# A change to a kernel

A Trainium2 kernel in raw Bass. Each change is traced through the code before it is run; then its result is given, and at the end why.

## The inputs

From the reference program:

~~~python
kernel_name = 'mk_gnn_resnorm_d1_gnn_r64_a62aba'
_drawn_inputs = setup_inputs
def setup_inputs(seed: int=0):
    np.random.seed(seed)
    _w = jnp.asarray
    def _rec_inputs():
        import jax
        import jax.numpy as jnp
        _gk = jax.random.key(seed)
        x = -0.0003713 + 1 * jax.random.normal(jax.random.fold_in(_gk, 1), (100000, 128), jnp.float32)
        src = jax.random.randint(jax.random.fold_in(_gk, 2), (50000,), 0, 100000, jnp.int32)
        dst = jnp.minimum((100000 * jax.random.uniform(jax.random.fold_in(_gk, 3), (50000,)) ** 2.0).astype(jnp.int32), 99999)
        _o = jnp.argsort(dst, stable=True)
        src = src[_o]
        dst = dst[_o]
        edge_attr_64 = 0.000155561 + 1.00019 * jax.random.normal(jax.random.fold_in(_gk, 11), (50000, 64), jnp.float32)
        return (x, src, dst, edge_attr_64)
    x, src, dst, edge_attr_64 = _rec_inputs()
    def _L0_gnn_setup():
        import jax, jax.numpy as jnp
        import numpy as np
        N, E, D, ED = (100000, 9375, 128, 64)
        RMS_EPS = 1.1920929e-07
        DEG_POWER = 0.5
        key = jax.random.key(seed)
        ks = jax.random.split(key, 12)
        s = 0.05
        return {'x': jax.random.normal(ks[0], (N, D), jnp.float32), 'edge_index': jax.random.randint(ks[1], (2, E), 0, N, jnp.int32), 'edge_attr': jax.random.normal(ks[2], (E, ED), jnp.float32), 'W1n': jax.random.normal(ks[3], (D, D), jnp.float32) * s, 'b1n': jnp.zeros((D,), jnp.float32), 'W2n': jax.random.normal(ks[4], (D, D), jnp.float32) * s, 'b2n': jnp.zeros((D,), jnp.float32), 'W1e': jax.random.normal(ks[5], (ED, D), jnp.float32) * s, 'b1e': jnp.zeros((D,), jnp.float32), 'W2e': jax.random.normal(ks[6], (D, D), jnp.float32) * s, 'b2e': jnp.zeros((D,), jnp.float32), 'gin_eps': jnp.float32(0.0), 'rms_w': jnp.ones((D,), jnp.float32)}
    _L0_gnn_all = _L0_gnn_setup()
    _L0_gnn_in = {k: v for k, v in _L0_gnn_all.items() if k in ('W1n', 'b1n', 'W2n', 'b2n', 'W1e', 'b1e', 'W2e', 'b2e', 'gin_eps', 'rms_w')}
    del _L0_gnn_all
    return {'x': x, 'src': src, 'dst': dst, 'edge_attr_64': edge_attr_64, 'L0_gnn_W1n': _L0_gnn_in['W1n'], 'L0_gnn_b1n': _L0_gnn_in['b1n'], 'L0_gnn_W2n': _L0_gnn_in['W2n'], 'L0_gnn_b2n': _L0_gnn_in['b2n'], 'L0_gnn_W1e': _L0_gnn_in['W1e'], 'L0_gnn_b1e': _L0_gnn_in['b1e'], 'L0_gnn_W2e': _L0_gnn_in['W2e'], 'L0_gnn_b2e': _L0_gnn_in['b2e'], 'L0_gnn_gin_eps': _L0_gnn_in['gin_eps'], 'L0_gnn_rms_w': _L0_gnn_in['rms_w']}
def setup_inputs(seed=0):
    import zlib
    import numpy as np
    out = dict(_drawn_inputs(seed))
    spreads = {'L0_gnn_b1n': (0.0, 0.413),
     'L0_gnn_b2n': (0.0, 0.1),
     'L0_gnn_b1e': (0.0, 2.0),
     'L0_gnn_b2e': (0.0, 2.0),
     'L0_gnn_rms_w': (1.0, 0.2)}
    factors = {'edge_attr_64': 6.833, 'L0_gnn_W1e': 6.826, 'L0_gnn_W2e': 5.415}
    for name, (base, spread) in spreads.items():
        noise = np.random.default_rng([zlib.crc32(name.encode()), seed]).standard_normal(out[name].shape)
        drawn = base * np.exp(spread * noise) if base else spread * noise
        out[name] = jnp.asarray(drawn.astype(out[name].dtype))
    for name, factor in factors.items():
        out[name] = (out[name] * factor).astype(out[name].dtype)
    return out
~~~

## The kernel

This version passes the check below. Parts that the changes do not touch are left out, as marked.

~~~python
import concourse.bass as bass
from concourse import mybir
from contextlib import ExitStack
class Count:
    def __init__(self, i, per, base):
        self.i, self.per, self.base = i, per, base
    def __add__(self, k):
        return Count(self.i, self.per, self.base + k)
    def __sub__(self, k):
        return Count(self.i, self.per, self.base - k)
    def __mul__(self, k):
        return Count(self.i, self.per * k, self.base * k)
    def __floordiv__(self, k):
        assert self.per % k == 0
        return Count(self.i, self.per // k, self.base // k)
    def value(self):
        return self.i * self.per + self.base
def build(nc, x, src, dst, edge_attr, W1n, b1n, W2n, b2n, W1e, b1e, W2e, b2e, gin_eps, rms_w, out):
    f32 = mybir.dt.float32
    bf16 = mybir.dt.bfloat16
    f16 = mybir.dt.float16
    i32 = mybir.dt.int32
    ALU = mybir.AluOpType
    ACT = mybir.ActivationFunctionType
    AXIS = mybir.AxisListType
    P = 128
    N, D = x.shape
    E, ED = edge_attr.shape
    RMS_EPS = 1.1920929e-07
    EPS_FLOOR = 1e-12
    LN_EPS = 1e-05
    TB = 4
    W = TB * P
    G, GB = 7, 14
    GT = GB * TB
    BATCHES = G * GB
    T = BATCHES * TB
    PAD = T * P - E
    PAD_P, PAD_K = PAD // GT, PAD % GT
    assert 0 < PAD < GT * P and PAD_K > 0 and PAD_P + 1 <= 16
    NO_NODE = 2 * N
    XS, XF = 40, 8
    SR = 4
    EB, ER = 2, 4
    LB = 4
    DR = 4
    TEMPS = 8
    SKIP = 1000000.0
    BIG = 65536.0
    RB = 4 * TB
    RELOADS = -(-T // RB)
    PAIR, JOIN_LAG = 2, 10
    JOINS = [(q + 1) * PAIR * GB + JOIN_LAG for q in range((G - 1) // PAIR)]
    assert (G - 1) % PAIR == 0 and JOINS[-1] < BATCHES - 1
    LOWS = 4
    HIGH = -(-N // P)
    NODES_N = -(-N // (LOWS * P))
    PADDED = LOWS * NODES_N
    DIGIT = 2048
    HEAVY = E // DIGIT
    PICK = NODES_N + HEAVY
    SPARE = NODES_N - P
    assert 0 < SPARE <= P and HIGH <= PADDED
    assert E < 65504 and (N + P) * 2 < 2 ** 24
    BN = 16
    ROWS = P * BN
    SPB = BN // TB
    BLOCKS = -(-N // ROWS)
    STEPS = SPB * BLOCKS
    STARTS = [max(N - ROWS * (i + 1), 0) for i in range(BLOCKS)]
    LAST_P = STARTS[-2] // BN
    assert STARTS[-2] % BN == 0 and 96 < LAST_P < P
    XR, AR = 4, 4
    RR, ZR = 4, 16
    OUT_LAG = 6
    OR = 4
    SPLIT = BLOCKS - 4
    LONE, ROUND = 34, SPB * XR
    BOTH = LONE + 5 * ROUND
    SA, SF = BOTH - 7, BOTH - 18
    agg_d = nc.dram_tensor("agg_scratch", (N + P, D), f32)
    agg_rows = agg_d[:, :]
    low_d = nc.dram_tensor("src_low_scratch", (T * P,), f16)
    ends_d = nc.dram_tensor("ends_scratch", (3 * G * P,), f32)
    sums_d = nc.dram_tensor("sums_scratch", (BATCHES * P, TB * D), f32)
    with ExitStack() as ctx:
        def sb(name, shape, dt=f32):
            return ctx.enter_context(nc.sbuf_tensor(name, shape, dt))
        def sem(name):
            return ctx.enter_context(nc.semaphore(name))
        def sems(name, n):
            return [sem(f"{name}{i}") for i in range(n)]
        ident = sb("ident", [P, P])
        iota_i = sb("iota_i", [P, HIGH], i32)
        iota_h = sb("iota_h", [P, HIGH], f16)
        ones_b = sb("ones_b", [P, P], bf16)
        w1e = sb("w1e", [ED, D])
        w2e = sb("w2e", [D, D])
        w1n = sb("w1n", [D, D])
        w2n = sb("w2n", [D, D])
        b1e_c = sb("b1e_c", [D, 1])
        b1n_c = sb("b1n_c", [D, 1])
# ... lines 103 to 121 left out
        def sb(name, shape, dt=f32):
            return counting.enter_context(nc.sbuf_tensor(name, shape, dt))
# ... lines 124 to 130 left out
        def sb(name, shape, dt=f32):
            return ctx.enter_context(nc.sbuf_tensor(name, shape, dt))
        reload = sb("reload", [P, 2, RB, D])
        scaled = sb("scaled", [P, SR, TB, D])
        joined = sb("joined", [P, G, D])
        tails = sb("tails", [P, G - 1, D])
        persistent, early = ctx, ctx.enter_context(ExitStack())
        def sb(name, shape, dt=f32):
            return early.enter_context(nc.sbuf_tensor(name, shape, dt))
# ... lines 140 to 168 left out
        same = sb("same", [P, G, P])
# ... lines 170 to 176 left out
        outer = sb("outer", [P, 2, G])
        fin_no_i = sb("fin_no_i", [P, 1], i32)
        fin_no = sb("fin_no", [P, 1])
        fin_len = sb("fin_len", [P, G])
        fin_dd = sb("fin_dd", [P, G])
# ... lines 182 to 184 left out
        def groups(a):
            return a.rearrange("p (r k) -> p r k", r=G)
        temps = [xs[:, XS - TEMPS + k, :, :].rearrange("p j d -> p (j d)")[:, 0:T] for k in range(TEMPS)]
        gidx, far, sca_f, eqn, new, fst, start, left = temps
        digits = early.enter_context(ExitStack())
        def sb(name, shape, dt=f32):
            return digits.enter_context(nc.sbuf_tensor(name, shape, dt))
# ... lines 192 to 197 left out
        def sb(name, shape, dt=f32):
            return setting.enter_context(nc.sbuf_tensor(name, shape, dt))
# ... lines 200 to 202 left out
        def sb(name, shape, dt=f32):
            return early.enter_context(nc.sbuf_tensor(name, shape, dt))
# ... lines 205 to 211 left out
        def sb(name, shape, dt=f32):
            return persistent.enter_context(nc.sbuf_tensor(name, shape, dt))
        on = sb("on", [P, OR, BN, D])
# ... lines 215 to 235 left out
        ps = [ctx.enter_context(nc.psum_tensor(f"bank{i}", [P, 512], f32)) for i in range(8)]
# ... lines 237 to 243 left out
        bias_in = sem("bias_in")
        consts = sem("consts")
        ident_s = sem("ident_s")
        step_set = sem("step_set")
# ... lines 248 to 251 left out
        iota_set = sem("iota_set")
        dst_set = sem("dst_set")
        dst_cols = sem("dst_cols")
        src_parts = sem("src_parts")
        src_cols = sem("src_cols")
        low_turned = sem("low_turned")
        low_ready = sem("low_ready")
        low_out = sem("low_out")
        high_hot = sem("high_hot")
        steps_ready = sem("steps_ready")
        counted = sem("counted")
        cnt_ready = sem("cnt_ready")
        cnt_parted = sem("cnt_parted")
        above_ready = sem("above_ready")
        above_turned = sem("above_turned")
        above_copied = sem("above_copied")
        heavy_found = sem("heavy_found")
        heavy_ranked = sem("heavy_ranked")
        heavy_slots = sem("heavy_slots")
        heavy_summed = sem("heavy_summed")
        table_ready = sem("table_ready")
        ends_ready = sem("ends_ready")
        ends_turned = sem("ends_turned")
        ends_taken = sem("ends_taken")
        ends_out = sem("ends_out")
        rows_in = sem("rows_in")
        lengths_ready = sem("lengths_ready")
        dd_ready = sem("dd_ready")
        dd_scaled = sem("dd_scaled")
        lists_ready = sem("lists_ready")
        waits_ready = sem("waits_ready")
        ea_in = sems("ea_in", ER)
        xs_in = sems("xs_in", XF)
        lowq_in = sems("lowq_in", 2)
        picks_ready = sem("picks_ready")
        first_counted = sem("first_counted")
        second_counted = sem("second_counted")
        first_picked = sem("first_picked")
        deg_picked = sem("deg_picked")
        deg_floored = sem("deg_floored")
        deg_ready = sem("deg_ready")
        ds_ready = sem("ds_ready")
        eaT_done = sem("eaT_done")
# ... lines 295 to 303 left out
        reloaded = sems("reloaded", 2)
        scattered = sems("scattered", 2)
        tails_in = sems("tails_in", len(JOINS))
        fin_summed = sem("fin_summed")
# ... lines 308 to 335 left out
        on_main = sem("on_main")
        on_act = sem("on_act")
        on_late = sem("on_late")
        block = ctx.enter_context(nc.Block())
        def at(n):
            return n.value() if isinstance(n, Count) else n
        def need(eng, s, value):
            assert not isinstance(value, Count) or value.base > 0
            if not (isinstance(value, int) and value <= 0):
                eng.wait_ge(s, at(value))
        def run(eng, first, rounds, unroll, step):
            with eng.Fori(0, rounds) as i:
                for u in range(first, first + unroll):
                    step(Count(i, unroll, u), u)
            return first + rounds * unroll
        def apart(eng, passed):
            eng.sem_inc(passed, 1)
        def live(n, total):
            return not isinstance(n, int) or 0 <= n < total
        def column(a, t):
            return a[:, bass.ds(at(t), 1)]
        CONSTS = 9
        ZERO_FIRST, ZERO_MORE, ZERO_THEN = 8, 14, 20
        ZERO_AHEAD = len(agg_zeroed)
        ZERO_BLOCKS = N // ROWS
        ZERO_DMAS = ZERO_BLOCKS + 2
        ZERO_REST = (N + P - ZERO_BLOCKS * ROWS) // BN
        assert (N + P - ZERO_BLOCKS * ROWS) % BN == 0 and 112 < ZERO_REST < P
        SRC_REST, DST_LOADS, WEIGHTS = G - 2 + 3, G - 2 + 6, 8
        COUNTS = (0, 1, 6, 7)
        FIN_LAG = 6
        def of_edge(r, p=0, k=0):
            return (G - 1 - r) * GT * P - PAD + p * GT + k
        def runs_of(edges, at_edge, rows, n):
            return bass.AP(edges.tensor, at_edge, [[GT, rows], [1, n]])
        def stores(s, batches):
            return 16 * len(range(s, batches, SR))
        def scatters(q):
            return sum(t % GT < GT - 1 for k in range(q % 2, q, 2) for t in range(k * RB, min((k + 1) * RB, T)))
        def in_group_order(a, i):
            return a[STARTS[i]:STARTS[i] + ROWS, :].rearrange("(p c) d -> p c d", p=P)
        def late(B):
            return isinstance(B, int) and B >= BLOCKS - 2
        def scaled_steps(n, u, lag, near):
            if not isinstance(n, int) or n < STEPS + 4:
                return [(n - lag, u - lag)] if live(n - lag, STEPS) else []
            def reached(i):
                return min(STEPS + 4 - lag + 2 * (i - STEPS - 4), i - near)
            return [(m, m) for m in range(reached(n), min(reached(n + 1), STEPS))]
        def act_tiles(m, w):
            B = m // SPB
            return (2, 3) if w < SF or isinstance(B, int) and (SPLIT <= B < BLOCKS - 2 or B == BLOCKS - 1) else (3,)
        def main_tiles(m, w):
            B = m // SPB
            return (0, 1) if w < SF or isinstance(B, int) and B >= SPLIT else (0, 1, 2)
        def late_tiles(B):
            return (2,) if B == BLOCKS - 2 else (0, 1)
        MAIN = STEPS - SPB
        def place(m, u):
            B, w = m // SPB, u // SPB
            return B, w % XR, (w + 1) % AR, u % SPB * TB
        def store_step(eng, k):
            B, o, c = BLOCKS - 1, (BLOCKS - 1) % OR, k * TB
            eng.wait_ge(on_late, SPB + k + 1)
            eng.wait_ge(on_act, B * SPB + k + 1)
            rows = out[0:STARTS[-2], :].rearrange("(p c) d -> p c d", c=BN)
            eng.dma_start(rows[0:96, c:c + TB, :], on[0:96, o, c:c + TB, :]).then_inc(out_sent[o], 16)
            eng.dma_start(rows[96:LAST_P, c:c + TB, :], on[96:LAST_P, o, c:c + TB, :]).then_inc(out_sent[o], 16)
        @block.sync
        def _(sp):
# ... lines 406 to 413 left out
            sp.dma_start(last_i[:, :], bass.AP(dst.tensor, GT * P - PAD - 1, [[1, 1], [GT * P, G]]),
                         allow_slow_non_contiguous=True).then_inc(last_in, 16)
            sp.wait_ge(zero_set, 1)
            def zero(first, last):
                for k in range(first, min(last, ZERO_BLOCKS)):
                    need(sp, agg_zeroed[k % ZERO_AHEAD], 16 * (k // ZERO_AHEAD))
                    sp.dma_start(agg_d[k * ROWS:(k + 1) * ROWS, :].rearrange("(p c) d -> p c d", p=P),
                                 zeros[:, :, :]).then_inc(agg_zeroed[k % ZERO_AHEAD], 16)
            zero(0, 2)
# ... lines 423 to 440 left out
            def row_loads(q):
                n = min(LB, BATCHES - q * LB) * W
                need(sp, picks_ready, (q - 1) * LB)
                sp.dma_start(lowq[:, q % 2, 0:n],
                             low_d[q * LB * W:q * LB * W + n].rearrange("(o c) -> o c", o=1).partition_broadcast(P)
                             ).then_inc(lowq_in[q % 2], 16)
            def edge_loads(c):
                s, r, k, n = c % ER, c * EB // GB, c * EB * TB % GT, EB * TB * ED
                def rows(lo, hi, skip):
                    sp.dma_start(ea[lo:hi, s, skip:, :].rearrange("p t d -> p (t d)"),
                                 bass.AP(edge_attr.tensor, of_edge(r, lo, k + skip) * ED,
                                         [[GT * ED, hi - lo], [1, n - skip * ED]])).then_inc(ea_in[s], 16)
                need(sp, eaT_done, (c - ER + 1) * EB)
                if r < G - 1:
                    rows(0, P, 0)
                else:
                    assert PAD_K == EB * TB
                    rows(PAD_P + (k == 0), P, 0)
            sp.wait_ge(low_out, 16)
# ... lines 460 to 463 left out
            zero(ZERO_THEN, ZERO_BLOCKS)
            rest = agg_d[ZERO_BLOCKS * ROWS:N + P, :]
            sp.dma_start(rest[0:112 * BN, :].rearrange("(p c) d -> p c d", p=112), zeros[0:112, :, :]
                         ).then_inc(agg_zeroed[ZERO_BLOCKS % ZERO_AHEAD], 16)
            sp.dma_start(rest[112 * BN:ZERO_REST * BN, :], zeros[0:(ZERO_REST - 112) * BN, 0, :]
                         ).then_inc(agg_zeroed[(ZERO_BLOCKS + 1) % ZERO_AHEAD], 16)
            def tail_loads(q):
                for s in range(SR):
                    sp.wait_ge(stored[s], stores(s, (q + 1) * PAIR * GB))
                sp.dma_start(tails[:, q * PAIR:(q + 1) * PAIR, :],
                             bass.AP(sums_d, (((q * PAIR + 1) * GB - 1) * P * TB + TB - 1) * D,
                                     [[TB * D, P], [GB * P * TB * D, PAIR], [1, D]])).then_inc(tails_in[q], 16)
# ... lines 476 to 481 left out
            def load_x(i):
                need(sp, z_ready, (i - XR + 1) * SPB)
                sp.dma_start(xn[:, i % XR, :, :], in_group_order(x, i)).then_inc(xn_in[i % XR], 16)
            def load_sums(i):
                joins = sp.value_load(waits_i[0:1, i:i + 1], min_val=16, max_val=16 * G)
                need(sp, cT_done, (i - AR + 1) * SPB)
                sp.wait_ge(fin_added, joins)
                sp.dma_start(ag[:, (i + 1) % AR, :, :], in_group_order(agg_d, i)).then_inc(ag_in[(i + 1) % AR], 16)
            sp.wait_ge(waits_ready, 1)
            sp.wait_ge(msg_ready, XS + XS)
# ... lines 492 to 507 left out
                elif C >= 0:
                    sp.wait_ge(on_main, (C + 1) * SPB)
                    sp.wait_ge(on_act, (C + 1) * SPB)
                    if late(C):
                        sp.wait_ge(on_late, SPB)
                    sp.dma_start(in_group_order(out, C), on[:, o, :, :]).then_inc(out_sent[o], 16)
            for o in range(OR):
                blocks = len(range(o, BLOCKS, OR))
                sp.wait_ge(out_sent[o], 16 * (blocks + (2 * SPB - 1) * int((BLOCKS - 1) % OR == o)))
        @block.gpsimd
        def _(pool):
            pool.memset(src_x[:, (G - 1) * GT:T], 0).then_inc(src_padded, 1)
            pool.memset(ident[:, :], 0.0).then_inc(consts, 1)
            pool.memset(low_m[:, :], 1.0).then_inc(consts, 1)
            pool.memset(up_m[:, :], 1.0).then_inc(consts, 1)
            pool.iota(iota_i[:, :], pattern=[[1, HIGH]], base=0, channel_multiplier=0).then_inc(consts, 1)
            pool.wait_ge(consts, 3)
            pool.affine_select(out=ident[:, :], in_=ident[:, :], compare_op=ALU.not_equal, fill=1.0, base=0,
                               pattern=[[-1, P]], channel_multiplier=1).then_inc(ident_s, 1)
            pool.iota(gidx_i[:, :, :], pattern=[[-GT * P, G], [1, GT]], base=(G - 1) * GT * P + 1,
                      channel_multiplier=GT).then_inc(consts, 1)
            pool.wait_ge(src_first, 16)
            COUNT_LEAD, MIX_LEAD = 16, 3
            def gather(b):
                if b == XS - TEMPS:
                    pool.wait_ge(lists_ready, 1)
                if b < XS - TEMPS:
                    need(pool, counted, min(BATCHES, b * TB - COUNT_LEAD))
                elif b < XS:
                    need(pool, m_done, b - (XS - TEMPS) - MIX_LEAD)
                else:
                    pool.wait_ge(msg_ready, b - XS + 1)
                if b * TB == GT:
                    pool.wait_ge(src_rest, 16 * SRC_REST)
                need(pool, xs_in[b % XF], b // XF * 16 * TB)
                for j in range(TB):
                    t = b * TB + j
                    pool.indirect_dma_start(out=xs[:, b % XS, j, :], out_offset=None, in_=x,
                                            in_offset=bass.IndirectOffsetOnAxis(ap=src_x[:, t:t + 1], axis=0)
                                            ).then_inc(xs_in[b % XF], 16)
            def refill(q):
                batches = min((q + 1) * RB, T) // TB
                for s in range(SR):
                    pool.wait_ge(stored[s], stores(s, batches))
                need(pool, scattered[q % 2], 16 * scatters(q))
                n = batches - q * RB // TB
                pool.dma_start(reload[:, q % 2, 0:n * TB, :].rearrange("p (b j) d -> p b (j d)", j=TB),
                               bass.AP(sums_d, q * P * RB * D, [[TB * D, P], [P * TB * D, n], [1, TB * D]])
                               ).then_inc(reloaded[q % 2], 16)
            def scatter(t):
                q, c = t // RB, t % RB
                if c == 0:
                    pool.wait_ge(reloaded[q % 2], 16 * (q // 2 + 1))
                if t % GT < GT - 1:
                    pool.indirect_dma_start(out=agg_rows,
                                            out_offset=bass.IndirectOffsetOnAxis(ap=sca_i[:, t:t + 1], axis=0),
                                            in_=reload[:, q % 2, c, :], in_offset=None,
                                            bounds_check=N - 1, oob_is_err=False).then_inc(scattered[q % 2], 16)
                if c == RB // 2 and q + 1 < RELOADS:
                    refill(q + 1)
            def last_block(r):
                return ((r + 1) * GT - 1) // RB
            def join(r):
                for k in (last_block(r), last_block(r) - 1):
                    pool.wait_ge(scattered[k % 2], 16 * scatters(k + 2))
                pool.wait_ge(fin_scaled, r + 1)
                need(pool, fin_added, 16 * r)
                pool.indirect_dma_start(out=agg_rows, out_offset=bass.IndirectOffsetOnAxis(ap=fin_i[:, r:r + 1], axis=0),
                                        in_=joined[:, r, :], in_offset=None, bounds_check=N + P - 1,
                                        oob_is_err=True, compute_op=ALU.add).then_inc(fin_added, 16)
            def scatter_and_join(t):
                scatter(t)
                for r in range(G - 1):
                    if t == (last_block(r) + 1) * RB + 3:
                        join(r)
            for b in range(4):
                gather(b)
            pool.iota(low_i[:, :], pattern=[[P, LOWS]], base=0, channel_multiplier=1).then_inc(consts, 1)
            pool.iota(fin_no_i[:, :], pattern=[[1, 1]], base=N, channel_multiplier=1).then_inc(consts, 1)
            pool.iota(starts_i[:, :], pattern=[[-ROWS, BLOCKS]], base=N - ROWS, channel_multiplier=0).then_inc(consts, 1)
            pool.memset(ones_b[:, :], 1.0).then_inc(consts, 1)
            pool.memset(step_m[:, :], 0.0).then_inc(step_set, 1)
            pool.affine_select(out=low_m[:, :], in_=low_m[:, :], compare_op=ALU.is_gt, fill=0.0, base=0,
                               pattern=[[-1, P]], channel_multiplier=1).then_inc(step_set, 1)
            pool.affine_select(out=up_m[:, :], in_=up_m[:, :], compare_op=ALU.is_gt, fill=0.0, base=0,
                               pattern=[[1, P]], channel_multiplier=-1).then_inc(step_set, 1)
            for k, (fill, base) in enumerate(((0.5, 0), (-0.5, 1), (0.5, 1 - P))):
                pool.wait_ge(step_set, 3 + k)
                pool.affine_select(out=step_m[:, :], in_=step_m[:, :], compare_op=ALU.not_equal, fill=fill, base=base,
                                   pattern=[[-1, P]], channel_multiplier=1).then_inc(step_set, 1)
            for b in range(4, XS):
                gather(b)
            for b in range(XS, BATCHES):
                gather(b)
            for k in range(ZERO_AHEAD):
                pool.wait_ge(agg_zeroed[k], 16 * len(range(k, ZERO_DMAS, ZERO_AHEAD)))
            refill(0)
            for t in range(T):
                scatter_and_join(t)
            join(G - 1)
            def node_step(n, u):
# ... lines 609 to 618 left out
                for m, w in scaled_steps(n, u, 18, 15):
# ... lines 620 to 627 left out
                    for j in main_tiles(m, w):
                        last = pool.tensor_scalar(on[:, o, h + j, :], z[:, v, j, :],
                                                  neg_mean[:, v // SPB, h + j:h + j + 1],
                                                  rstd[:, v // SPB, h + j:h + j + 1], ALU.add, ALU.mult)
                    last.then_inc(on_main, 1)
            node_step(BOTH - 1, BOTH - 1)
# ... lines 634 to 639 left out
        def _(act):
# ... lines 641 to 647 left out
            act.dma_start(dst_x[PAD_P:PAD_P + 1, G - 1, PAD_K + 1:], runs_of(dst, 0, 1, GT - PAD_K + 1)).then_inc(dst_in, 16)
            act.wait_ge(consts, 4)
            act.activation(iota_h[:, :], iota_i[:, :], ACT.Copy).then_inc(iota_set, 1)
            act.wait_ge(dst_in, 16 * DST_LOADS)
# ... lines 652 to 661 left out
            def count_step(b, u):
                need(act, counted, b - 1)
                for j in range(TB):
                    act.activation(steps[:, u % 2, j, :], iota_h[:, 0:P], ACT.Sign,
                                   bias=column(dst_step, b * TB + j)).then_inc(steps_ready, 1)
# ... lines 667 to 675 left out
            def take_inputs(b, u):
                act.wait_ge(eaT_done, at(b + 1))
                need(act, h_done, b - 1)
                act.activation(eaT[:, u % 2, :], ps[2][0:ED, :], ACT.Copy).then_inc(eaT_ready, 1)
            def join_scale(r, bank, k):
                act.activation(joined[:, r, :], bank[:, k * D:(k + 1) * D], ACT.Copy, scale=fin_dd[:, r:r + 1]
                               ).then_inc(fin_scaled, 1)
# ... lines 683 to 726 left out
            def root_variance(k, c):
                act.wait_ge(variance_ready, at(k + 1))
                need(act, rstd_ready, k - 1)
                act.activation(spread[:, c % 2, :], variance[:, c % 2, :], ACT.Sqrt, bias=ln_eps[:, 0:1],
                               scale=1.0 / D).then_inc(spread_ready, 1)
# ... lines 732 to 776 left out
            run(act, 36, 5, ROUND, node_step)
            assert 36 + 5 * ROUND == SF + 20
            for n in range(run(act, SF + 20, 5, ROUND, node_step), STEPS + 16):
                node_step(n, n)
# ... lines 781 to 783 left out
        def _(dve):
            done = [0]
            def link(ins):
                done[0] += 1
                ins.then_inc(dchain, 1)
                dve.wait_ge(dchain, done[0])
            def g3(a):
                return groups(a[:, :])
            dve.memset(dst_x[:, G - 1, :], NO_NODE)
            dve.memset(dst_x[:, 0, GT + 1:GT + 2], NO_NODE).then_inc(dst_padded, 1)
            dve.memset(zeros[:, :, :], 0.0).then_inc(zero_set, 1)
            dve.memset(rms_eps[:, :], RMS_EPS)
            dve.memset(outer[:, :, :], 0.0)
            link(dve.memset(ln_eps[:, :], LN_EPS * RMS_EPS))
            dve.wait_ge(dst_in, 16 * DST_LOADS)
            dve.tensor_scalar(hi_i[:, :, :], dst_x[:, :, 1:GT + 1], 7, None, ALU.arith_shift_right)
            link(dve.tensor_scalar(lo_i[:, :, :], dst_x[:, :, 1:GT + 1], P - 1, None, ALU.bitwise_and))
            dve.tensor_copy(g3(dst_hi), hi_i[:, :, :])
            dve.tensor_scalar(g3(dst_step), lo_i[:, :, :], -1.0, 0.5, ALU.mult, ALU.add).then_inc(dst_cols, 1)
            dve.wait_ge(src_first, 16)
            dve.wait_ge(src_rest, 16 * SRC_REST)
            dve.tensor_scalar(src_hi_i[:, :], src_x[:, :], 9, None, ALU.arith_shift_right)
            dve.tensor_scalar(src_lo_i[:, :], src_x[:, :], LOWS * P - 1, None, ALU.bitwise_and).then_inc(src_parts, 1)
            dve.wait_ge(dst_set, 1)
            dve.wait_ge(consts, 5)
            here, before, after = dst_f[:, :, 1:GT + 1], dst_f[:, :, 0:GT], dst_f[:, :, 2:GT + 2]
            link(dve.tensor_copy(groups(gidx), gidx_i[:, :, :]))
            dve.tensor_tensor(groups(new), here, before, ALU.not_equal)
            dve.tensor_tensor(g3(cont), here, before, ALU.is_equal)
            dve.tensor_scalar(far, gidx, -BIG, None, ALU.add)
            link(dve.tensor_tensor(groups(eqn), here, after, ALU.is_equal))
            dve.tensor_tensor(fst, gidx, new, ALU.mult)
            link(dve.scalar_tensor_tensor(left, eqn, -1.0, far, ALU.add, ALU.mult))
            for r in range(G):
                last = dve.tensor_tensor_scan(start[:, r * GT:(r + 1) * GT], fst[:, r * GT:(r + 1) * GT],
                                              fst[:, r * GT:(r + 1) * GT], 0.0, ALU.max, ALU.max)
            link(last)
            dve.tensor_copy(ends[:, 0, :], dst_f[:, :, GT])
            dve.tensor_copy(ends[:, 1, :], groups(start)[:, :, GT - 1])
            dve.tensor_reduce(ends[:, 2, :], groups(left), AXIS.X, ALU.max).then_inc(ends_ready, 1)
            link(dve.scalar_tensor_tensor(groups(sca_f), groups(eqn), SKIP, here, ALU.mult, ALU.add))
            dve.tensor_copy(sca_i[:, :], sca_f)
            dve.wait_ge(iota_set, 1)
            dve.wait_ge(dst_cols, 1)
            def count_step(b, u):
                need(dve, counted, b - 1)
                for j in range(TB):
                    dve.tensor_scalar(oh_hi[:, u % 2, j, :], iota_h[:, :], column(dst_hi, b * TB + j), None,
                                      ALU.is_equal).then_inc(high_hot, 1)
            count_step(0, 0)
            count_step(1, 1)
            run(dve, 2, BATCHES // 2 - 1, 2, count_step)
            dve.wait_ge(consts, CONSTS)
            dve.tensor_copy(low_no[:, :], low_i[:, :])
            dve.memset(bias[:, :, :, :], 0.0)
            dve.tensor_copy(fin_no[:, :], fin_no_i[:, :])
            dve.wait_ge(bias_in, 32)
            for k in range(3):
                link(dve.tensor_copy(bias_p[:, k, :, :], bias_r[:, :, :]))
                if k < 2:
                    link(dve.tensor_tensor(bias_r[:, :, :], bias_r[:, :, :], bias_p[:, k, :, :], ALU.subtract))
            link(dve.tensor_scalar(bias_p[:, 0, :, :], bias_p[:, 0, :, :], ident[0:3, 0:1], None, ALU.mult))
            for k in range(1, 3):
                link(dve.scalar_tensor_tensor(bias_p[:, 0, :, :], bias_p[:, k, :, :], ident[0:3, k:k + 1],
                                              bias_p[:, 0, :, :], ALU.mult, ALU.add))
            dve.tensor_copy(bias[0:3, :, :, :], bias_p[:, 0, :, :].unsqueeze(2).to_broadcast([3, 2, TB, D])
                            ).then_inc(bias_ready, 1)
            dve.wait_ge(counted, BATCHES)
            dve.tensor_copy(cnt[:, 0:512], ps[0][:, :])
            dve.tensor_copy(cnt[:, 512:HIGH], ps[1][:, 0:HIGH - 512]).then_inc(cnt_ready, 1)
            dve.tensor_copy(iota_x[:, 0:NODES_N], iota_h[:, 0:NODES_N])
            dve.memset(above_t[:, 1, :], 0.0)
            dve.memset(ones_f[:, :], 1.0)
            dve.memset(has_n[:, 2:3], 0.0)
            dve.memset(digit_i[:, :, HIGH:PADDED], 0)
            def pick_column(u, c):
                return dve.tensor_scalar(picks[:, u % 2, c, :], lowq[:, u // LB % 2, u % LB * W:(u % LB + 1) * W],
                                         low_no[:, c:c + 1], None, ALU.is_equal)
            dve.wait_ge(lowq_in[0], 16)
            for c in range(LOWS):
# ... lines 864 to 869 left out
            link(dve.tensor_copy(cnt_i[:, 512:HIGH], ps[5][:, 0:HIGH - 512]))
            dve.tensor_scalar(digit_i[:, 0, 0:HIGH], cnt_i[:, :], DIGIT - 1, None, ALU.bitwise_and)
            link(dve.tensor_scalar(digit_i[:, 1, 0:HIGH], cnt_i[:, :], 65536 - DIGIT, None, ALU.bitwise_and))
            dve.tensor_copy(cnt[:, :], digit_i[:, 1, :]).then_inc(above_ready, 1)
            dve.tensor_copy(table[:, :, 0:NODES_N], digit_i[:, 0, :].rearrange("p (n c) -> p c n", c=LOWS))
# ... lines 875 to 884 left out
            link(dve.tensor_reduce(any_n[:, :], above_t[:, :, :], AXIS.X, ALU.max))
            dve.tensor_scalar(has_n[:, 3:4], any_n[:, 0:1], 0.0, None, ALU.is_gt)
            dve.tensor_scalar(has_n[:, 0:2], any_n[:, :], 0.0, None, ALU.is_gt).then_inc(heavy_found, 1)
            dve.tensor_reduce(over_g[:, :, :], rows_b[:, 1:3, :, :], AXIS.X, ALU.max)
            link(dve.tensor_reduce(within_g[:, :, :], masked[:, :, :, :], AXIS.X, ALU.max))
# ... lines 890 to 895 left out
            for c in range(2):
                last = dve.tensor_scalar(name_n[:, c, :], slot_n[:, c, :], low_no[:, c:c + 1], None, ALU.mult)
            last.then_inc(heavy_slots, 1)
            for r in range(G - 2, -1, -1):
# ... lines 900 to 906 left out
            link(dve.tensor_tensor(groups(start), groups(start), outer[:, 0, :].unsqueeze(2).to_broadcast([P, G, GT]),
                                   ALU.max))
            link(dve.scalar_tensor_tensor(length[:, :], start, -1.0, gidx, ALU.mult, ALU.add))
            link(dve.tensor_scalar(length[:, :], length[:, :], 1.0, None, ALU.add))
            dve.reciprocal(length[:, :], length[:, :]).then_inc(lengths_ready, 1)
            link(dve.tensor_tensor(fin_len[:, :], groups(left)[:, :, GT - 1], outer[:, 1, :], ALU.max))
            link(dve.tensor_tensor(fin_len[:, :], fin_len[:, :], groups(start)[:, :, GT - 1], ALU.add))
            link(dve.tensor_scalar(fin_len[:, :], fin_len[:, :], -1.0, BIG + 1.0, ALU.mult, ALU.add))
            dve.reciprocal(fin_len[:, :], fin_len[:, :]).then_inc(lengths_ready, 1)
            dve.tensor_scalar(flag[:, 0, :], within_g[:, 0, :], 0.0, None, ALU.is_equal)
            dve.tensor_scalar(flag[:, 1, :], ends[:, 0, :], float(N), None, ALU.is_lt)
            link(dve.tensor_scalar(away[:, :], ends[:, 0, :], fin_no[:, 0:1], None, ALU.subtract))
            link(dve.tensor_tensor(flag[:, 0, :], flag[:, 0, :], flag[:, 1, :], ALU.mult))
            link(dve.tensor_tensor(fin_f[:, :], away[:, :], flag[:, 0, :], ALU.mult))
            link(dve.tensor_scalar(fin_f[:, :], fin_f[:, :], fin_no[:, 0:1], None, ALU.add))
            dve.tensor_copy(fin_i[:, :], fin_f[:, :]).then_inc(lists_ready, 1)
            dve.wait_ge(wts_in, 16 * WEIGHTS)
            link(dve.tensor_scalar(eps1[:, :], eps1[:, :], 1.0, None, ALU.add))
            dve.tensor_scalar(eps_sign[:, :], eps1[:, :], 0.0, 2.0, ALU.is_ge, ALU.mult)
            link(dve.scalar_tensor_tensor(eps_abs[:, :], eps1[:, :], -1.0, eps1[:, :], ALU.mult, ALU.max))
            link(dve.tensor_scalar(eps_abs[:, :], eps_abs[:, :], EPS_FLOOR, None, ALU.max))
            link(dve.scalar_tensor_tensor(eps1[:, :], eps_sign[:, :], -1.0, eps_abs[:, :], ALU.add, ALU.mult))
            dve.tensor_scalar(w1n[:, :], w1n[:, :], eps1[:, 0:1], None, ALU.mult)
            link(dve.reciprocal(eps_inv[:, :], eps1[:, :]))
            dve.wait_ge(dd_ready, 2)
            link(dve.tensor_scalar(dd[:, :], dd[:, :], eps_inv[:, 0:1], None, ALU.mult))
            dve.memset(groups(dd[:, :])[:, :, GT - 1], 1.0)
            dve.tensor_scalar(fin_dd[:, :], fin_dd[:, :], eps_inv[:, 0:1], None, ALU.mult).then_inc(dd_scaled, 1)
            dve.wait_ge(last_in, 16)
            dve.tensor_copy(last_f[:, :], last_i[:, :])
            dve.memset(waits_f[:, :], 0.0)
            link(dve.tensor_copy(starts_f[:, :], starts_i[:, :]))
            link(dve.tensor_scalar(starts_f[:, :], starts_f[:, :], 0.0, None, ALU.max))
            for g in range(G):
                link(dve.scalar_tensor_tensor(waits_f[:, :], starts_f[:, :], last_f[:, g:g + 1], waits_f[:, :],
                                              ALU.is_le, ALU.add))
            link(dve.tensor_scalar(waits_f[:, :], waits_f[:, :], 1.0, 16.0, ALU.max, ALU.mult))
            dve.tensor_copy(waits_i[:, :], waits_f[:, :]).then_inc(waits_ready, 1)
            dve.wait_ge(src_cols, 2)
            def degree(b, u, j):
                if j == 0:
                    dve.wait_ge(first_counted, at(b + 1))
                    need(dve, ds_ready, b - DR + 1)
                if j == TB // 2:
                    dve.wait_ge(second_counted, at(b + 1))
                return dve.scalar_tensor_tensor(picked[:, j, :], iota_x[:, :], column(src_hi, b * TB + j),
                                                ps[COUNTS[j]][:, 0:PICK], ALU.is_equal, ALU.mult,
                                                accum_out=deg[:, u % DR, j:j + 1])
            def floor_degrees(b, u):
                dve.wait_ge(deg_picked, at(b + 1))
                dve.tensor_scalar(deg[:, u % DR, :], deg[:, u % DR, :], 1.0, None, ALU.max).then_inc(deg_floored, 1)
            def invert_degrees(b, u):
                dve.wait_ge(deg_floored, at(b + 1))
                dve.reciprocal(deg[:, u % DR, :], deg[:, u % DR, :]).then_inc(deg_ready, 1)
            def sum_tile(b, u, j):
                if j == 0:
                    dve.wait_ge(weighed, at(b + 1))
                    need(dve, scaled_ready, b - 1)
                need(dve, summed, b * TB + j)
                dve.scalar_tensor_tensor(sums[:, u % 2, j, :], sums[:, (u - (j == 0)) % 2, (j - 1) % TB, :],
                                         column(cont, b * TB + j), weights[:, u % 2, j, :], ALU.mult, ALU.add
                                         ).then_inc(summed, 1)
            def messages(b, u, slot):
                dve.wait_ge(xs_in[u % XF], at((b // XF + 1) * (16 * TB)))
                dve.wait_ge(m_done, at(b + 1))
                need(dve, weighed, b - 1)
                dve.tensor_tensor(msg[:, u % 2, :, :].rearrange("p j d -> p (j d)"), ps[4 + u % 2][:, :],
                                  xs[:, slot, :, :].rearrange("p j d -> p (j d)"), ALU.add
                                  ).then_inc(msg_ready, 1)
            def edge_step(b, u, slot):
# ... lines 977 to 1008 left out
            def invert_spread(k, c):
                dve.wait_ge(spread_ready, at(k + 1))
                need(dve, on_act, (k - 3) * SPB)
                need(dve, on_main, (k - 3) * SPB)
                dve.reciprocal(rstd[:, c % 4, :], spread[:, c % 2, :]).then_inc(rstd_ready, 1)
            def set_offset(k, c):
                dve.wait_ge(rstd_ready, at(k + 1))
                dve.tensor_tensor(offset[:, c % 4, :], neg_mean[:, c % 4, :], rstd[:, c % 4, :], ALU.mult
                                  ).then_inc(offset_ready, 1)
            def part_means(k, c):
                dve.wait_ge(parts_ready, at(k + 1))
                dve.scalar_tensor_tensor(between[:, c % 2, :], apart2[:, c % 2, :], 32.0, apart2[:, c % 2, :],
                                         ALU.mult, ALU.mult).then_inc(between_ready, 1)
                need(dve, on_main, (k - 3) * SPB)
                dve.tensor_scalar(neg_mean[:, c % 4, :], mean2[:, c % 2, :], -0.5, None, ALU.mult
                                  ).then_inc(mean_ready, 1)
            def sum_parts(k, c):
                dve.wait_ge(between_ready, at(k + 1))
                dve.tensor_tensor(total[:, c % 2, :], between[:, c % 2, :], within[:, c % 2, :], ALU.add
                                  ).then_inc(total_ready, 1)
            def set_variance(k, c):
                dve.wait_ge(total_ready, at(k + 1))
                need(dve, spread_ready, k - 1)
                dve.scalar_tensor_tensor(variance[:, c % 2, :], ssq[:, c % 4, :], LN_EPS, total[:, c % 2, :],
                                         ALU.mult, ALU.add).then_inc(variance_ready, 1)
            def chain(n, u, lag, phase, of_late, operation):
                k = (n - lag) // SPB
                if u % SPB == phase and live(k, BLOCKS) and late(k) == of_late:
                    operation(k, (u - lag) // SPB)
            def finish(m, w, tiles, finished):
                v, B, o, h = w % ZR, m // SPB, w // SPB % OR, w % SPB * TB
                if h == 0:
                    dve.wait_ge(rstd_ready, at(B + 1))
                    dve.wait_ge(mean_ready, at(B + 1))
                    need(dve, out_sent[o], B // OR * 16)
                for j in tiles:
                    last = dve.tensor_scalar(on[:, o, h + j, :], z[:, v, j, :], neg_mean[:, v // SPB, h + j:h + j + 1],
                                             rstd[:, v // SPB, h + j:h + j + 1], ALU.add, ALU.mult)
                last.then_inc(finished, 1)
            def node_step(n, u):
                both = u >= BOTH
                m, s = n - 4, (u - 4) % RR
                if live(m, STEPS):
# ... lines 1052 to 1054 left out
                    dve.tensor_tensor(res[:, s, :, :].rearrange("p j d -> p (j d)"), ps[4 + s % 2][:, :],
                                      xn[:, xsl, h:h + TB, :].rearrange("p j d -> p (j d)"),
                                      ALU.add).then_inc(res_ready, 1)
                chain(n, u, 13, 1, True, set_variance)
                chain(n, u, 15, 3, True, set_offset)
                k, c = (n - 12) // SPB, (u - 12) // SPB % 2
                if u % SPB == 0 and live(k, BLOCKS):
                    dve.wait_ge(stats_ready, at((k + 1) * SPB))
                    dve.tensor_tensor(apart2[:, c, :], stats[:, c, :, 1], stats[:, c, :, 4], ALU.subtract)
                    dve.tensor_tensor(within[:, c, :], stats[:, c, :, 2], stats[:, c, :, 5], ALU.add)
                    dve.tensor_tensor(mean2[:, c, :], stats[:, c, :, 1], stats[:, c, :, 4], ALU.add
                                      ).then_inc(parts_ready, 1)
                m, s = n - 7, (u - 7) % RR
# ... lines 1068 to 1075 left out
                if live(m, STEPS):
# ... lines 1077 to 1079 left out
                    last.then_inc(stats_ready, 1)
                chain(n, u, 13, 1, False, part_means)
                chain(n, u, 14, 2, False, sum_parts)
                chain(n, u, 15, 3, False, set_variance)
                k, c = (n - 17) // SPB, (u - 17) // SPB
                if u % SPB == 1 and live(k, BLOCKS) and not late(k):
# ... lines 1086 to 1089 left out
                if u % SPB == 2 and live(k, BLOCKS) and not late(k) and not (isinstance(k, int) and k == BLOCKS - 3):
                    set_offset(k, c)
                chain(n, u, 12, 0, True, part_means)
                chain(n, u, 14, 2, True, invert_spread)
                m, w = n - 7, u - 7
                v, s = w % ZR, w % 4
                if live(m, STEPS):
# ... lines 1097 to 1099 left out
                    if both:
                        need(dve, on_main, m - ZR + 1)
                        dve.wait_ge(xsc_ready, at(m - SA + 1))
                        dve.tensor_tensor(z[:, v, :, :].rearrange("p j d -> p (j d)"), ps[7][:, :],
                                          xsc[:, w % 2, :, :].rearrange("p j d -> p (j d)"), ALU.add).then_inc(z_ready, 1)
                    else:
                        dve.wait_ge(rms_ready, at(m + 1))
# ... lines 1107 to 1122 left out
        def _(pe):
# ... lines 1124 to 1131 left out
            def count_step(b, u):
                s = u % 2
                for j in range(TB):
                    pe.wait_ge(high_hot, at(b * TB + j + 1))
                    pe.wait_ge(steps_ready, at(b * TB + j + 1))
                    first = isinstance(b, int) and b == 0 and j == 0
                    end = isinstance(b, int) and b == BATCHES - 1 and j == TB - 1
                    pe.matmul(ps[0][:, :], steps[:, s, j, :], oh_hi[:, s, j, 0:512], start=first, stop=end)
                    last = pe.matmul(ps[1][:, 0:HIGH - 512], steps[:, s, j, :], oh_hi[:, s, j, 512:HIGH],
                                     start=first, stop=end)
                last.then_inc(counted, 1)
# ... lines 1143 to 1148 left out
            pe.matmul(ps[4][:, :], step_m[:, :], cnt[:, 0:512], start=True, stop=True)
            pe.matmul(ps[5][:, 0:HIGH - 512], step_m[:, :], cnt[:, 512:HIGH], start=True, stop=True).then_inc(cnt_parted, 1)
            pe.wait_ge(above_ready, 1)
            above = cnt[:, :].rearrange("p (n c) -> p c n", c=LOWS)
# ... lines 1153 to 1157 left out
            pe.matmul(ps[4][:, 0:2], up_m[:, :], has_n[:, 0:2], start=True, stop=False)
            pe.matmul(ps[4][:, 0:2], ones_f[:, :], has_n[:, 2:4], start=False, stop=True).then_inc(heavy_ranked, 1)
            pe.wait_ge(heavy_slots, 1)
            for c in range(LOWS):
# ... lines 1162 to 1168 left out
            pe.wait_ge(wts_in, 16 * WEIGHTS)
            pe.wait_ge(consts, CONSTS)
            pe.wait_ge(bias_ready, 1)
            def pick_counts(b, u, half):
                pe.wait_ge(picks_ready, at(b + 1))
                need(pe, deg_picked if half else first_picked, b)
                for j in range(TB // 2):
                    tile = half * TB // 2 + j
                    for c in range(LOWS):
                        last = pe.matmul(ps[COUNTS[tile]][:, 0:PICK], picks[:, u % 2, c, tile * P:(tile + 1) * P],
                                         table[:, c, :], start=c == 0, stop=c == LOWS - 1)
                last.then_inc(second_counted if half else first_counted, 1)
            def turn_inputs(b, u):
                c = u // EB
                pe.wait_ge(ea_in[c % ER], at((b // (EB * ER) + 1) * 16))
                apart(pe, pe_passed)
                for j in range(TB):
                    last = pe.transpose(ps[2][0:ED, j * P:(j + 1) * P], ea[:, c % ER, u % EB * TB + j, :], ident[:, :])
                last.then_inc(eaT_done, 1)
            def join_tails(r, bank, k, of):
                pe.matmul(bank[:, k * D:(k + 1) * D], same[:, r, :], of, start=True, stop=True).then_inc(fin_summed, 1)
            def edge_step(b, u):
                s, r = u % 2, (u - 1) % 2
                if live(b, BATCHES):
                    pe.wait_ge(eaT_ready, at(b + 1))
                    need(pe, h_ready, b)
                    if b - 1 in JOINS:
                        pe.wait_ge(fin_scaled, PAIR * (JOINS.index(b - 1) + 1))
                    pe.matmul(ps[3][:, :], w1e[:, :], eaT[:, s, :], start=True, stop=True).then_inc(h_done, 1)
                if live(b + 1, BATCHES):
                    turn_inputs(b + 1, u + 1)
# ... lines 1200 to 1225 left out
            def node_step(n, u):
# ... lines 1227 to 1250 left out
                if live(m, STEPS):
# ... lines 1252 to 1254 left out
                    need(pe, hn_ready, m - 1)
                    pe.matmul(ps[2 + s][:, :], w1n[:, :], cT[:, s, :], start=True, stop=True).then_inc(hn_done, 1)
            for n in range(8):
                node_step(n, n)
            for n in range(run(pe, 8, 11, ROUND, node_step), STEPS + 4):
                node_step(n, n)
_INS = ['x', 'src', 'dst', 'edge_attr_64', 'L0_gnn_W1n', 'L0_gnn_b1n', 'L0_gnn_W2n', 'L0_gnn_b2n', 'L0_gnn_W1e',
        'L0_gnn_b1e', 'L0_gnn_W2e', 'L0_gnn_b2e', 'L0_gnn_gin_eps', 'L0_gnn_rms_w']
def kernel(**inputs):
# ... lines 1264 to 1269 left out
    for name in _INS:
# ... lines 1271 to 1273 left out
        args.append(nc.dram_tensor(f"in_{name}", a.shape, _mybir.dt.from_np(a.dtype), kind="ExternalInput").ap())
    out = nc.dram_tensor("out_0", arrays["in_x"].shape, _mybir.dt.float32, kind="ExternalOutput").ap()
# ... lines 1276 to 1279 left out
~~~

## The check

Each version is built for the chip and then run in the instruction-level simulator with its race detector on. The run must end, and the outputs must be finite and agree with the reference within bounds. A version can fail by a data race, a semaphore race, a deadlock, NaN or inf, wrong values, a read of memory that it has not written, or a refusal by the build. The simulator fills memory that was never written with NaN and refuses most reads of bytes that still belong to an earlier tile.

## Change 1, to the kernel above

~~~diff
--- before.py
+++ after.py
@@ -46,6 +46,7 @@
     DR = 4
     TEMPS = 8
     SKIP = 1000000.0
+    assert N + P + T * P < NO_NODE
     BIG = 65536.0
     RB = 4 * TB
     RELOADS = -(-T // RB)
@@ -78,7 +79,7 @@
     LONE, ROUND = 34, SPB * XR
     BOTH = LONE + 5 * ROUND
     SA, SF = BOTH - 7, BOTH - 18
-    agg_d = nc.dram_tensor("agg_scratch", (N + P, D), f32)
+    agg_d = nc.dram_tensor("agg_scratch", (N + P + T * P, D), f32)
     agg_rows = agg_d[:, :]
     low_d = nc.dram_tensor("src_low_scratch", (T * P,), f16)
     ends_d = nc.dram_tensor("ends_scratch", (3 * G * P,), f32)
@@ -561,8 +562,7 @@
                 if t % GT < GT - 1:
                     pool.indirect_dma_start(out=agg_rows,
                                             out_offset=bass.IndirectOffsetOnAxis(ap=sca_i[:, t:t + 1], axis=0),
-                                            in_=reload[:, q % 2, c, :], in_offset=None,
-                                            bounds_check=N - 1, oob_is_err=False).then_inc(scattered[q % 2], 16)
+                                            in_=reload[:, q % 2, c, :], in_offset=None).then_inc(scattered[q % 2], 16)
                 if c == RB // 2 and q + 1 < RELOADS:
                     refill(q + 1)
             def last_block(r):
@@ -822,6 +822,7 @@
             dve.tensor_copy(ends[:, 1, :], groups(start)[:, :, GT - 1])
             dve.tensor_reduce(ends[:, 2, :], groups(left), AXIS.X, ALU.max).then_inc(ends_ready, 1)
             link(dve.scalar_tensor_tensor(groups(sca_f), groups(eqn), SKIP, here, ALU.mult, ALU.add))
+            link(dve.scalar_tensor_tensor(sca_f, gidx, float(N + P - 1), sca_f, ALU.add, ALU.min))
             dve.tensor_copy(sca_i[:, :], sca_f)
             dve.wait_ge(iota_set, 1)
             dve.wait_ge(dst_cols, 1)
~~~

### Trace

1. Hunks in order.
   - A build-time assert `N + P + T * P < NO_NODE`.
   - `agg_d` grows from N + P rows to N + P + T*P rows. `agg_rows` follows it.
   - `scatter` drops `bounds_check=N - 1, oob_is_err=False`. It touches the row indices in `sca_i`, `agg_d` and the unchanged `scattered`.
   - DVE gains one linked `scalar_tensor_tensor` over `sca_f` and `gidx`, which adds one count to `dchain`.

2. Constants: N=100000, E=50000, GT=14*4=56, BATCHES=98, T=392, T*P=50176, PAD=176, PAD_P=3, PAD_K=8, NO_NODE=200000. The assert reads 100000+128+50176=150304 < 200000, which is true. N, P, T and NO_NODE are all set above it.

3. DRAM: 150304*128*4 = 76,955,648 bytes, against 24 GiB of HBM per core pair. The largest byte offset stays below 2^31.

4. Which values does `gidx` hold? The iota has `pattern=[[-GT * P, G], [1, GT]]`, `base=(G - 1) * GT * P + 1` and `channel_multiplier=GT`.
   - r=0, p=0, k=0: 6*7168+1 = 43009.
   - r=0, p=127, k=55: 43009+7112+55 = 50176.
   - r=3, p=0, k=0: 21505.
   - r=6, p=0, k=0: 1.

   So every (p, t) has its own number from 1 to 50176. Adding N+P-1 = 100127 gives 100128 to 150303. The last row of `agg_d` is 150303, so there is no off-by-one. All sums are below 2^24 and exact in fp32.

5. What does the minimum select?
   - A run end with a real node has `eqn`=0 and `here` <= 99999, below 100128, so the node survives.
   - A non-end has 1000000+here, so its own spare row is taken.
   - A padding edge has here=200000. With `eqn`=1 the value is 1200000; the last pad, beside the first real edge, has `eqn`=0 and 200000. Both exceed 150303, so both take spare rows. This is what the new assert protects.

   No index is left outside the tensor, so losing the bounds check loses no protection that a value needs.

6. Is the new DVE instruction ordered with its neighbours? `gidx` was written under `link(dve.tensor_copy(groups(gidx), gidx_i[:, :, :]))`. `sca_f` is written by the linked line just above. The new instruction is linked too, before `dve.tensor_copy(sca_i[:, :], sca_f)`. The Trainium skill's vector engine page says the drain alone does not make a same-engine read-after-write safe; here the semaphore wait does. The output coincides exactly with in1 and there are two tensor inputs, so the split-halves overlap danger of 2x_2P does not arise. Both operands are [P, T] f32 views in SBUF starting at partition 0. `link` counts in `done[0]`, so the later `dchain` targets rise by one together.

7. Do the temps still hold these values then? `gidx` and `sca_f` are temps 0 and 2, in xs slots 32 and 34. `gather` at b=32 waits `pool.wait_ge(lists_ready, 1)`, which comes much later on DVE than the new line. `start` and `left` are other slots. Pool's scatter follows all gathers, so the `lists_ready` wait stands before it reads `sca_i`.

8. Can two scatters now write one row? Spare rows are unique per edge, and real rows are written once per run end. Within one 128-row DMA no destination repeats, so the repeated-index warning for scatters is not triggered.

9. Can spare writes meet other accesses of `agg_d`? Zeroing stops at `rest = agg_d[ZERO_BLOCKS * ROWS:N + P, :]`. `load_sums` reads `a[STARTS[i]:STARTS[i] + ROWS, :]`, ending at row 99999. `join` is bounded by `N + P - 1` = 100127. The first spare row is 100128, one past it. Nothing printed reads a spare row, so its unwritten neighbours are never fetched.

10. Sources: t=0 reads `reload[:, 0, 0, :]`, t=200 reads q=12, c=8, and t=390 reads q=24, c=6. Each follows its wait on `reloaded`. `refill` already moved all 128 partitions, so newly landed rows come from written bytes. t=55 and t=391 are still skipped by `t % GT < GT - 1`.

11. Semaphores: each scatter still adds 16, and `scatters(q)` counts issued DMAs, not landed rows. `refill` still waits `16 * scatters(q)`, so extra traffic can delay but cannot break the count. The joins wait on the same totals, and `load_sums` waits on `fin_added`, so slower scatters move the readers with them.

12. Is an indirect DMA without `bounds_check` accepted? The gather from `x` is issued in that form already, with the offset on the input side. Pool issues both, and the skill names GpSimd for indirect transfers.

13. Parts of edge_step and node_step are left out; the printed users of `agg_d` and `sca_i` settle the question. The riskiest new access is the scatter at spare rows without `bounds_check`, closed by `(N + P + T * P, D)` and the `ALU.min` bound of 150303. The forecast is a pass, with some doubt over how the checker treats a scatter without `bounds_check`.

Verdict before the run: it passes the check (chance of passing: 88 in 100).

### Result

The version passed the check. It also gave the right result on a Trainium2 chip.

## Why change 1 passed

A near version failed with a data race:

~~~text
RaceCondition: Single-core race (core 0)
WRITE(agg_scratch) without proper synchronization with prior op WRITE(agg_scratch) that updates scattered0 to 16, but this WRITE only waited on scattered0 >= 0. Both are SDMA packets (numbered per (queue, engine) ring, over the whole run, in the order their producers registered them): prior is packet #393 on SWDGE queue 0 (qPoolDynamic) engine 2; current is packet #394 on SWDGE queue 0 (qPoolDynamic) engine 2: same ring (engine 2), but no packet from #393 up to (not including) #394 carries DMB or WB, and a bit on the later packet itself orders nothing before it. Remedy: DMB or WB on the earlie [cut]
[cut]
~~~

From that version to this one (the hunks that bear on the fault; 5 others are left out):

~~~diff
--- before.py
+++ after.py
@@ -47,4 +47,5 @@
     TEMPS = 8
     SKIP = 1000000.0
+    assert N + P + T * P < NO_NODE
     BIG = 65536.0
     RB = 4 * TB
@@ -79,5 +80,5 @@
     BOTH = LONE + 5 * ROUND
     SA, SF = BOTH - 7, BOTH - 18
-    agg_d = nc.dram_tensor("agg_scratch", (N + P, D), f32)
+    agg_d = nc.dram_tensor("agg_scratch", (N + P + T * P, D), f32)
     agg_rows = agg_d[:, :]
     low_d = nc.dram_tensor("src_low_scratch", (T * P,), f16)
@@ -564,6 +563,5 @@
                     pool.indirect_dma_start(out=agg_rows,
                                             out_offset=bass.IndirectOffsetOnAxis(ap=sca_i[:, t:t + 1], axis=0),
-                                            in_=reload[:, q % 2, c, :], in_offset=None,
-                                            bounds_check=N + P - 1, oob_is_err=True).then_inc(scattered[q % 2], 16)
+                                            in_=reload[:, q % 2, c, :], in_offset=None).then_inc(scattered[q % 2], 16)
                 if c == RB // 2 and q + 1 < RELOADS:
                     refill(q + 1)
@@ -824,7 +823,5 @@
             dve.tensor_reduce(ends[:, 2, :], groups(left), AXIS.X, ALU.max).then_inc(ends_ready, 1)
             link(dve.scalar_tensor_tensor(groups(sca_f), groups(eqn), SKIP, here, ALU.mult, ALU.add))
-            dve.wait_ge(fin_named, 1)
-            link(dve.tensor_copy(fin_no[:, :], fin_no_i[:, :]))
-            link(dve.tensor_scalar(sca_f, sca_f, fin_no[:, 0:1], None, ALU.min))
+            link(dve.scalar_tensor_tensor(sca_f, gidx, float(N + P - 1), sca_f, ALU.add, ALU.min))
             dve.tensor_copy(sca_i[:, :], sca_f)
             dve.wait_ge(iota_set, 1)
~~~

The easiest place to break is where parked indices go once `bounds_check=N - 1, oob_is_err=False` no longer drops them: every non-end and padding edge of an issued scatter (`t % GT < GT - 1`) is now really written. The near version clamped them with `dve.tensor_scalar(sca_f, sca_f, fin_no[:, 0:1], None, ALU.min)`, where `fin_no` is N plus the partition. Each partition then had one parking row for all its tiles, and successive scatters wrote it again.

The message reports this: two WRITEs to `agg_scratch`, the prior updating `scattered0` to 16, the later having waited only on `scattered0 >= 0`. The likely pair is t=0 and t=1; the message does not name the indices. The same ring gives no order, which the message states and the Trainium skill's DMA page also says of two writes through one engine.

The changed line, `scalar_tensor_tensor(sca_f, gidx, float(N + P - 1), sca_f, ALU.add, ALU.min)`, gives each (partition, tile) its own row from 100128 to 150303. The enlarged `(N + P + T * P, D)` holds them, and `N + P + T * P < NO_NODE` keeps padding above them, so scatters never share a row. In the starting kernel the bounds check did this by dropping parked rows. Join rows end at 100127 and node blocks at 99999, so no printed reader touches a spare row.

The trace in hindsight. The forecast was right. Step 8 decided it: unique spare rows mean no two scatters meet; steps 4, 5 and 9 supply the range, the selection and the separation from zeroing, joins and reads. Recounted: 43009 + 7112 + 55 = 50176, plus 100127 gives 150303, the last of 150304 rows. Step 6's shape and dtype of the `xs` views rest on a declaration left out. The doubt over a scatter without `bounds_check` is settled for this build, simulator run and chip run; the chip's result was reported right.

To carry over. When an indirect scatter stops dropping out-of-range rows and parks them instead, check that parking rows are distinct across all unordered scatters, not only within one, that the tensor covers their whole range, and that the sentinel lies above it.
